# A change to a kernel

A Trainium2 kernel in raw Bass. Each change is traced through the code before it is run; then its result is given, and at the end why.

## The inputs

From the reference program:

~~~python
kernel_name = 'mk_conv_seq_d4_conv_nchw256_r2_d023ee'
~~~

The reference program's inputs, by name, type and shape:

~~~text
x: float32 [4, 128, 32, 32]
L0_conv_w_conv: float32 [64, 128]
L0_conv_w_gap: float32 [128, 128]
L1_conv_q_w: float32 [16, 128]
L1_conv_q_b: float32 [16]
L1_conv_q_g: float32 [16]
L1_conv_q_beta: float32 [16]
L1_conv_q_mean: float32 [16]
L1_conv_q_var: float32 [16]
L1_conv_k_w: float32 [16, 128]
L1_conv_k_b: float32 [16]
L1_conv_k_g: float32 [16]
L1_conv_k_beta: float32 [16]
L1_conv_k_mean: float32 [16]
L1_conv_k_var: float32 [16]
L1_conv_v_w: float32 [128, 128]
L1_conv_v_b: float32 [128]
L1_conv_v_g: float32 [128]
L1_conv_v_beta: float32 [128]
L1_conv_v_mean: float32 [128]
L1_conv_v_var: float32 [128]
L1_conv_gamma: float32 [1]
L2_conv_wa: float32 [16, 128]
L2_conv_ga: float32 [16]
L2_conv_ba: float32 [16]
L2_conv_ma: float32 [16]
L2_conv_va: float32 [16]
L2_conv_ws: float32 [16, 128]
L2_conv_gs: float32 [16]
L2_conv_bs: float32 [16]
L2_conv_ms: float32 [16]
L2_conv_vs: float32 [16]
L2_conv_gama: float32 [1]
L3_conv_w_in: float32 [16, 128]
L3_conv_w_out: float32 [128, 16]
~~~

## The kernel

This version passes the check below. Parts that the changes do not touch are left out, as marked.

~~~python
from contextlib import ExitStack
import numpy as np
import concourse.bass as bass
from concourse import mybir
ALU = mybir.AluOpType
ACT = mybir.ActivationFunctionType
AX = mybir.AxisListType
F32 = mybir.dt.float32
F32R = mybir.dt.float32r
BF16 = mybir.dt.bfloat16
P = 128
B, C, H, W = 4, 128, 32, 32
N = H * W
HALF = N // 2
CH = N // P
POOL = 8
HID = C // 8
G = 32
KS3 = 3 * G
WIN = P + 2 * W
WPAD = 256
M = 16
BM = B * M
NBINS = 90
EPS = 1e-5
Q, K, A_, S_, V = range(5)
RING = 3
L0_HEAD = [("split", 0), ("gap", 0), ("gate", 0), ("val0", 0)]
def l0_chunk(i):
    s = [("gram", i)]
    if i >= 1:
        s += [("norm0", i - 1), ("mix", i - 1)]
    return s
# ... lines 34 to 36 left out
SCORES = [[("score", i)] for i in range(CH)]
ATTEND = [[("scoreT", j)] + ([("attend", j - 1)] if j else []) for j in range(CH)]
# ... lines 39 to 43 left out
L12_ALL = (L1_HEAD + sum(SCORES, []) + [("shift1", 0)] + sum(ATTEND, [])
           + [("attend", CH - 1), ("x2", 0)] + L2_HEAD + sum(L2_MID, []) + L2_TAIL)
def steady():
    s = L1_HEAD + L0_HEAD
    for i in range(CH):
        s = s + SCORES[i] + (L0_CHUNKS[i // 2] if i % 2 == 0 else [])
    s = s + [("shift1", 0)] + L0_CHUNKS[4]
    for j in range(CH):
        s = s + ATTEND[j]
    s = s + [("attend", CH - 1), ("x2", 0)] + L0_CHUNKS[5] + L2_HEAD
    rest = [[("near", 0), ("near", 1)], [("chan", 0)], L0_CHUNKS[6], [("shift2", 0), ("chanT", 0)],
            L0_CHUNKS[7], [("nearT", 0), ("nearT", 1)], L0_TAIL[:2], [("xkeep", 0), ("join", 0)], L0_TAIL[2:], L2_TAIL]
    return s + sum(rest, [])
STEADY = steady()
USES_TILE = {"gap", "gate", "val0", "gram", "qproj", "kproj", "val1", "score", "shift1", "scoreT",
             "aproj", "sproj", "x2T", "near", "chan", "shift2", "chanT", "nearT", "xproj"}
def tiles_of(schedule):
    return {s: n for n, s in enumerate(x for x in schedule if x[0] in USES_TILE)}
T_FIRST, T_STEADY, T_LAST = tiles_of(L0_ALL), tiles_of(STEADY), tiles_of(L12_ALL)
class Phase:
    def __init__(self, schedule, tiles, a, b, base, turn, per_turn):
        self.schedule, self.tiles, self.a, self.b = schedule, tiles, a, b
        self.base, self.turn, self.per_turn = base, turn, per_turn
    def slot(self, step):
        return (self.base + self.tiles[step]) % 2
    def used(self, step):
        return self.turn * (self.per_turn // 2) + (self.base + self.tiles[step]) // 2
def phases(engine):
    n1, n2 = len(T_FIRST), len(T_STEADY)
    assert n2 % 2 == 0
    yield Phase(L0_ALL, T_FIRST, 0, None, 0, 0, 0)
    if UNROLL:
        for t in range(B - 1):
            yield Phase(STEADY, T_STEADY, t + 1, t, n1, t, n2)
    else:
        with engine.Fori(0, B - 1) as t:
            yield Phase(STEADY, T_STEADY, t + 1, t, n1, t, n2)
    yield Phase(L12_ALL, T_LAST, None, B - 1, n1 + n2 * (B - 1), 0, 0)
UNROLL = False
def conv_seq(nc, x, rows_w, rows_p, scal, wg_t, w_conv, win_t, wout_t, ident_in, near_in, chain_in,
             flip_in, cas_in, bins_in, region_in, gains_in, out):
    with ExitStack() as ctx:
        def sb(name, shape, dt=F32):
            return ctx.enter_context(nc.sbuf_tensor(name, shape, dt))
        def sem(name):
            return ctx.enter_context(nc.semaphore(name))
        tile = [ctx.enter_context(nc.psum_tensor(f"tile{i}", [P, N], F32)) for i in range(2)]
        acc0 = ctx.enter_context(nc.psum_tensor("acc0", [P, N], F32))
        acc1 = ctx.enter_context(nc.psum_tensor("acc1", [P, N], F32))
# ... lines 93 to 100 left out
        near = sb("near", [P, 3, WIN])
# ... lines 102 to 121 left out
        bias = sb("bias", [P, 5])
# ... lines 123 to 144 left out
        full = sb("full", [KS3, 2, N])
        v1 = sb("v1", [P, CH, P])
        nmax1 = sb("nmax1", [P, CH])
        sum1 = sb("sum1", [P, CH])
        log1 = sb("log1", [P, CH])
        shf = sb("shf", [P, CH])
        shf_h = sb("shf_h", [P, CH], F32R)
        diag = sb("diag", [P, CH, P])
        junk = sb("junk", [P, N], BF16)
        e1 = sb("e1", [P, RING, N])
        x2 = sb("x2", [P, N])
        x2T = sb("x2T", [P, CH, P])
# ... lines 157 to 188 left out
        xe = zneg[0:BM, :]
        yout = x3
        tile_full = [sem(f"tile_full{i}") for i in range(2)]
        tile_free = [sem(f"tile_free{i}") for i in range(2)]
        names = """x_first_in x_rest_in weights_in const_in cas_in std_ready small_dve bias_ready wfold_ready wT_full wT_ready
            masks_ready diag_zero
            xh_ready xl_ready pooled_ready gapT_ready gate_h_ready gate_ready v0_ready
# ... lines 196 to 205 left out
        @block.sync
        def _(sp):
            for b in range(B):
                sp.dma_start(xin[:, b, :], x[b]).then_inc(s["x_rest_in" if b else "x_first_in"], 16)
                if b == 0:
                    for dst, src in ((ident, ident_in), (wgT, wg_t), (wc, w_conv), (rp, rows_p), (rw, rows_w),
# ... lines 212 to 225 left out
        def _(pe):
            def mm(o, lhsT, rhs, start, stop, skip=False):
                return nc.tensor.matmul(o, lhsT, rhs, start=start, stop=stop, skip_group_check=skip)
            pe.wait_ge(s["weights_in"], 16 * 6)
# ... lines 230 to 235 left out
            for ph in phases(pe):
                a, b = ph.a, ph.b
                def begin(step):
                    pe.wait_ge(tile_free[ph.slot(step)], ph.used(step))
                    return tile[ph.slot(step)]
                def end(step, ins):
                    ins.then_inc(tile_full[ph.slot(step)], 1)
                for step in ph.schedule:
                    name, i = step
# ... lines 245 to 249 left out
                    elif name == "gate":
                        pe.wait_ge(s["gapT_ready"], a + 1)
                        t = begin(step)
                        end(step, mm(t[:, 0:P], wc[:], gapT[:], True, True))
                    elif name == "val0":
                        pe.wait_ge(s["gate_ready"], a + 1)
                        pe.wait_ge(s["xl_ready"], a + 1)
                        t = begin(step)
# ... lines 258 to 272 left out
                    elif name == "mix":
                        pe.wait_ge(s["e0_ready"], a * CH + i + 1)
                        pe.wait_ge(s["v0n_ready"], a * CH + i + 1)
                        if i == 0:
                            pe.wait_ge(s["x1_ready"], a)
                        for h in range(2):
                            hc = slice(h * HALF, (h + 1) * HALF)
                            last = mm(acc0[:, hc], v0n[:, i, :], e0[:, i % RING, hc], i == 0, i == CH - 1)
                        last.then_inc(s["e0_used"], 1)
                        if i == CH - 1:
                            pass
                    elif name in ("qproj", "kproj", "aproj", "sproj"):
                        k = {"qproj": Q, "kproj": K, "aproj": A_, "sproj": S_}[name]
                        src = x1 if k in (Q, K) else x2
                        pe.wait_ge(s["x1_ready" if k in (Q, K) else "x2_ready"], b + 1)
                        t = begin(step)
                        for h in range(2):
# ... lines 290 to 292 left out
                    elif name == "val1":
                        pe.wait_ge(s["x1_ready"], b + 1)
                        t = begin(step)
                        for u in range(CH):
# ... lines 297 to 299 left out
                    elif name == "score":
                        pe.wait_ge(s["q_ready"], b + 1)
                        pe.wait_ge(s["k_ready"], b + 1)
                        t = begin(step)
                        for h in range(2):
# ... lines 305 to 307 left out
                    elif name in ("shift1", "shift2"):
                        pe.wait_ge(s["diag_ready"], 2 * b + (1 if name == "shift1" else 2))
                        t = begin(step)
                        for u in range(CH):
                            last = nc.tensor.transpose(t[0:KS3, u * P:(u + 1) * P], diag[:, u, 0:KS3], ident[:])
                        end(step, last)
                    elif name == "scoreT":
                        pe.wait_ge(s["qs2_ready"], 2 * b + 1)
                        t = begin(step)
                        for h in range(2):
# ... lines 318 to 320 left out
                    elif name == "attend":
                        pe.wait_ge(s["e1_ready"], b * CH + i + 1)
                        pe.wait_ge(s["v1_ready"], b + 1)
                        if i == 0:
                            pe.wait_ge(s["zelu_ready"], b)
                        for h in range(2):
                            hc = slice(h * HALF, (h + 1) * HALF)
                            last = mm(acc1[:, hc], v1[:, i, :], e1[:, i % RING, hc], i == 0, i == CH - 1)
                        last.then_inc(s["e1_used"], 1)
                    elif name == "x2T":
                        pe.wait_ge(s["x2_ready"], b + 1)
# ... lines 332 to 336 left out
                    elif name == "chan":
                        pe.wait_ge(s["x2T_ready"], b + 1)
                        pe.wait_ge(s["masks_ready"], 3)
                        t = begin(step)
# ... lines 341 to 347 left out
                    elif name in ("near", "nearT"):
# ... lines 349 to 353 left out
                        else:
                            pe.wait_ge(s["qs2_ready"], 2 * b + 2)
                            lhs, rhs = ks, qs2
                        t = begin(step)
# ... lines 358 to 428 left out
        def _(act):
# ... lines 430 to 432 left out
            nc.scalar.activation(wT[:, 0:4, :], acc1[:, 0:4 * P].rearrange("p (k c) -> p k c", k=4),
                                 ACT.Copy).then_inc(s["wT_ready"], 1)
            nc.scalar.activation(wT[:, 4, :], acc0[:, 0:P], ACT.Copy).then_inc(s["wT_ready"], 1)
            for ph in phases(act):
                a, b = ph.a, ph.b
                def take(step):
                    act.wait_ge(tile_full[ph.slot(step)], ph.used(step) + 1)
                    return tile[ph.slot(step)]
                def free(step, ins):
                    ins.then_inc(tile_free[ph.slot(step)], 1)
                for step in ph.schedule:
                    name, i = step
                    if name == "gap":
                        t = take(step)
                        nc.scalar.activation(gapT[:], t[0:POOL * POOL, 0:P], ACT.Relu,
                                             scale=float(POOL * POOL) / N).then_inc(s["gapT_ready"], 1)
                        act.wait_ge(s["gapT_ready"], a + 1)
                        act.sem_inc(tile_free[ph.slot(step)], 1)
                    elif name == "gate":
                        t = take(step)
                        nc.scalar.activation(gate_h[:], t[:, 0:P], ACT.Copy).then_inc(s["gate_h_ready"], 1)
                    elif name == "val0":
                        t = take(step)
                        if True:
                            act.wait_ge(s["v0n_ready"], a * CH)
                        nc.scalar.activation(v0[:].rearrange("p u c -> p (u c)"), t[:, :],
                                             ACT.Copy).then_inc(s["v0_ready"], 1)
                        act.wait_ge(s["v0_ready"], a + 1)
                        act.sem_inc(tile_free[ph.slot(step)], 1)
                    elif name == "gram":
                        t = take(step)
                        act.wait_ge(s["nmax0_ready"], a * CH + i + 1)
                        act.wait_ge(s["e0_used"], a * CH + max(i - RING + 1, 0))
                        nc.scalar.activation(e0[:, i % RING, :], t[:, :], ACT.Exp, bias=nmax0[:, i:i + 1],
                                             accum_out=sum0[:, i:i + 1]).then_inc(s["e0_ready"], 1)
                        act.wait_ge(s["e0_ready"], a * CH + i + 1)
                        act.sem_inc(tile_free[ph.slot(step)], 1)
                    elif name in ("qproj", "kproj"):
                        k = Q if name == "qproj" else K
                        t = take(step)
                        act.wait_ge(s["bias_ready"], 2)
                        if k == Q:
                            act.wait_ge(s["qs2_ready"], 2 * b)
                        nc.scalar.activation((qs if k == Q else ks)[:], t[0:KS3, :], ACT.Identity,
                                             bias=bias[0:KS3, k:k + 1]).then_inc(s["hi_ready"], 1)
                    elif name in ("aproj", "sproj"):
                        k = A_ if name == "aproj" else S_
                        t = take(step)
                        if k == A_:
                            act.wait_ge(s["e1_ready"], (b + 1) * CH)
                        nc.scalar.activation((qs if k == A_ else ks)[:], t[0:KS3, :], ACT.Relu,
                                             bias=bias[0:KS3, k:k + 1]).then_inc(s["hi_ready"], 1)
                    elif name == "val1":
                        t = take(step)
                        act.wait_ge(s["e1_used"], b * CH)
                        nc.scalar.activation(v1[:].rearrange("p u c -> p (u c)"), t[:, :],
                                             ACT.Copy).then_inc(s["v1_ready"], 1)
                        act.wait_ge(s["v1_ready"], b + 1)
                        act.sem_inc(tile_free[ph.slot(step)], 1)
                    elif name == "score":
                        t = take(step)
                        act.wait_ge(s["nmax1_ready"], b * (CH + 2) + i + 1)
                        nc.scalar.activation(junk[:], t[:, :], ACT.Exp, bias=nmax1[:, i:i + 1],
                                             accum_out=sum1[:, i:i + 1]).then_inc(s["sum1_ready"], 1)
                        act.wait_ge(s["sum1_ready"], b * 2 * CH + i + 1)
                        act.sem_inc(tile_free[ph.slot(step)], 1)
                    elif name in ("shift1", "shift2"):
                        r = 1 if name == "shift1" else 2
                        act.wait_ge(s["sum1_ready"], b * 2 * CH + CH * r)
                        nc.scalar.activation(log1[:], sum1[:], ACT.Ln).then_inc(s["log1_ready"], 1)
                    elif name == "scoreT":
                        t = take(step)
                        act.wait_ge(s["e1_used"], b * CH + max(i - RING + 1, 0))
                        nc.scalar.activation(e1[:, i % RING, :], t[:, :], ACT.Exp).then_inc(s["e1_ready"], 1)
                        act.wait_ge(s["e1_ready"], b * CH + i + 1)
                        act.sem_inc(tile_free[ph.slot(step)], 1)
                    elif name == "x2T":
                        t = take(step)
                        act.wait_ge(s["acc1_full"], b)
                        nc.scalar.activation(x2T[:].rearrange("p u c -> p (u c)"), t[:, :],
                                             ACT.Copy).then_inc(s["x2T_ready"], 1)
                        act.wait_ge(s["x2T_ready"], b + 1)
                        act.sem_inc(tile_free[ph.slot(step)], 1)
                    elif name == "xkeep":
                        act.wait_ge(s["x2_ready"], b + 1)
                        act.wait_ge(s["x3s_ready"], b)
                        nc.scalar.activation(xkeep[:], x2[:], ACT.Identity, scale=keep[:], bias=ngama[:]
                                             ).then_inc(s["xkeep_ready"], 1)
                    elif name == "chan":
                        t = take(step)
                        act.wait_ge(s["nmaxc_ready"], b + 1)
                        nc.scalar.activation(ec[:], t[:, 0:P], ACT.Exp, bias=nmaxc[:], accum_out=sumc[:]
                                             ).then_inc(s["ec_ready"], 1)
                        act.wait_ge(s["ec_ready"], b + 1)
                        act.sem_inc(tile_free[ph.slot(step)], 1)
                    elif name == "chanT":
                        t = take(step)
                        nc.scalar.activation(ecT[:], t[:, 0:P], ACT.Copy).then_inc(s["ecT_ready"], 1)
                        act.wait_ge(s["ecT_ready"], b + 1)
                        act.sem_inc(tile_free[ph.slot(step)], 1)
                    elif name == "near":
                        t = take(step)
                        act.wait_ge(s["nmax1_ready"], b * (CH + 2) + CH + i + 1)
                        if i == 0:
                            act.wait_ge(s["shf_ready"], 2 * b + 1)
                        for u in range(4 * i, 4 * i + 4):
                            nc.scalar.activation(junk[:, (u % 4) * WPAD:(u % 4) * WPAD + WIN], t[:, (u % 4) * WPAD:(u % 4) * WPAD + WIN], ACT.Exp,
                                                 bias=nmax1[:, u:u + 1], accum_out=sum1[:, u:u + 1]
                                                 ).then_inc(s["sum1_ready"], 1)
                        act.wait_ge(s["sum1_ready"], b * 2 * CH + CH + 4 * i + 4)
                        act.sem_inc(tile_free[ph.slot(step)], 1)
                    elif name == "nearT":
                        t = take(step)
                        tv = t[:, :].rearrange("p (u w) -> p u w", w=WPAD)[:, :, 0:WIN]
                        nc.scalar.activation(e2[:, 4 * i:4 * i + 4, :], tv, ACT.Exp).then_inc(s["e2_ready"], 1)
                        act.wait_ge(s["e2_ready"], 2 * b + i + 1)
                        act.sem_inc(tile_free[ph.slot(step)], 1)
                    elif name == "x3":
                        act.wait_ge(s["zneg_ready"], b + 1)
                        nc.scalar.activation(zexp[:], zneg[:], ACT.Exp).then_inc(s["zexp_ready"], 1)
            act.wait_ge(s["hart_full"], 1)
            nc.scalar.activation(power[:].rearrange("p j m -> p (j m)"), acc0[:, 0:HALF],
# ... lines 555 to 564 left out
        def _(dve):
            vec = nc.vector
            par = [rp[:, :, i] for i in range(6)]
            dve.wait_ge(s["weights_in"], 16 * 6)
            vec.tensor_scalar(var[:], par[4], EPS, None, ALU.add).then_inc(s["small_dve"], 1)
            dve.wait_ge(s["std_ready"], 1)
            small = [1]
            def link(ins):
                small[0] += 1
                ins.then_inc(s["small_dve"], 1)
                dve.wait_ge(s["small_dve"], small[0])
            link(vec.reciprocal(rstd[:], std[:]))
# ... lines 577 to 583 left out
            link(vec.tensor_tensor(dev3[:], dev2[:], par[2], ALU.add))
            vec.tensor_tensor(bias[:], dev3[:], par[5], ALU.add).then_inc(s["bias_ready"], 1)
            link(vec.tensor_tensor(scale[:, V:V + 1], scale[:, V:V + 1], sc[:, 0:1], ALU.mult))
            link(vec.tensor_tensor(vb[:], dev3[:, V:V + 1], sc[:, 0:1], ALU.mult))
# ... lines 588 to 594 left out
            for ph in phases(dve):
                a, b = ph.a, ph.b
                def take(step):
                    dve.wait_ge(tile_full[ph.slot(step)], ph.used(step) + 1)
                    return tile[ph.slot(step)]
                for step in ph.schedule:
                    name, i = step
                    if name == "split":
                        if isinstance(a, int) and a == 0:
                            dve.wait_ge(s["x_first_in"], 16)
                        else:
                            dve.wait_ge(s["x_rest_in"], 16 * (B - 1))
                            dve.wait_ge(s["e0_used"], a * CH)
                        xa = xin[:, a, :]
                        vec.tensor_copy(xh[:], xa).then_inc(s["xh_ready"], 1)
# ... lines 610 to 614 left out
                    elif name == "gate":
                        t = take(step)
                        dve.wait_ge(s["gate_h_ready"], a + 1)
                        vec.tensor_tensor(gate_l[:], t[:, 0:P], gate_h[:].bitcast(F32),
                                          ALU.subtract).then_inc(s["gate_ready"], 1)
                        dve.wait_ge(s["gate_ready"], a + 1)
                        dve.sem_inc(tile_free[ph.slot(step)], 1)
                    elif name == "gram":
                        t = take(step)
                        vec.tensor_reduce(nmax0[:, i:i + 1], t[:, :], AX.X, ALU.max,
                                          negate=True).then_inc(s["nmax0_ready"], 1)
                    elif name == "norm0":
                        dve.wait_ge(s["e0_ready"], a * CH + i + 1)
                        dve.wait_ge(s["v0_ready"], a + 1)
                        vec.reciprocal(rec0[:, i:i + 1], sum0[:, i:i + 1]).then_inc(s["rec0_ready"], 1)
                        dve.wait_ge(s["rec0_ready"], a * CH + i + 1)
                        vec.tensor_scalar(v0n[:, i, :], v0[:, i, :], rec0[:, i:i + 1], None,
                                          ALU.mult).then_inc(s["v0n_ready"], 1)
                    elif name == "x1":
                        dve.wait_ge(s["e0_used"], (a + 1) * CH)
                        vec.tensor_tensor(x1[:], acc0[:, :], xin[:, a, :], ALU.add).then_inc(s["x1_ready"], 1)
                    elif name in ("qproj", "kproj"):
                        k = Q if name == "qproj" else K
# ... lines 638 to 641 left out
                        vec.scalar_tensor_tensor(out=dst, in0=t[r, :], scalar=bias[r, k:k + 1],
                                                 in1=dst.bitcast(F32), op0=ALU.add, op1=ALU.subtract
                                                 ).then_inc(s["q_ready" if k == Q else "k_ready"], 1)
                        dve.wait_ge(s["q_ready" if k == Q else "k_ready"], b + 1)
                        dve.sem_inc(tile_free[ph.slot(step)], 1)
                    elif name in ("aproj", "sproj"):
                        k = A_ if name == "aproj" else S_
                        r = slice(2 * G, 3 * G) if k == A_ else slice(G, 2 * G)
                        dst = (qs if k == A_ else ks)[r, :]
                        t = take(step)
                        dve.wait_ge(s["hi_ready"], 4 * b + 3 + (k == S_))
                        vec.tensor_scalar(full[r, k - A_, :], t[r, :], bias[r, k:k + 1], 0.0, ALU.add,
                                          ALU.max).then_inc(s["full_ready"], 1)
                        dve.wait_ge(s["full_ready"], 2 * b + 1 + (k == S_))
                        dve.sem_inc(tile_free[ph.slot(step)], 1)
                        vec.tensor_tensor(dst, full[r, k - A_, :], dst.bitcast(F32), ALU.subtract
                                          ).then_inc(s["a_ready" if k == A_ else "s_ready"], 1)
                    elif name == "score":
                        t = take(step)
                        vec.tensor_reduce(nmax1[:, i:i + 1], t[:, :], AX.X, ALU.max,
                                          negate=True).then_inc(s["nmax1_ready"], 1)
                    elif name in ("shift1", "shift2"):
                        n = 2 * b + (1 if name == "shift1" else 2)
                        dve.wait_ge(s["log1_ready"], n)
                        vec.tensor_tensor(shf[:], nmax1[:], log1[:], ALU.subtract).then_inc(s["shf_ready"], 1)
                        dve.wait_ge(s["shf_ready"], n)
                        vec.tensor_copy(shf_h[:], shf[:]).then_inc(s["shf_h_ready"], 1)
# ... lines 669 to 676 left out
                        t = take(step)
                        vec.tensor_tensor(qs2[:], t[0:KS3, :], qs[:].bitcast(F32), ALU.add
                                          ).then_inc(s["qs2_ready"], 1)
                        dve.wait_ge(s["qs2_ready"], n)
                        dve.sem_inc(tile_free[ph.slot(step)], 1)
                    elif name == "x2":
                        dve.wait_ge(s["e1_used"], (b + 1) * CH)
                        vec.scalar_tensor_tensor(out=x2[:], in0=acc1[:, :], scalar=vb[:], in1=x1[:],
                                                 op0=ALU.add, op1=ALU.add).then_inc(s["x2_ready"], 1)
                    elif name == "near":
                        t = take(step)
                        tv = t[:, :].rearrange("p (u w) -> p u w", w=WPAD)[:, :, 0:WIN]
                        vec.tensor_reduce(nmax1[:, 4 * i:4 * i + 4], tv, AX.X, ALU.max,
                                          negate=True).then_inc(s["nmax1_ready"], 1)
                    elif name == "chan":
                        t = take(step)
                        vec.tensor_reduce(nmaxc[:], t[:, 0:P], AX.X, ALU.max, negate=True
                                          ).then_inc(s["nmaxc_ready"], 1)
                        dve.wait_ge(s["ec_ready"], b + 1)
                        vec.reciprocal(recc[:], sumc[:]).then_inc(s["recc_ready"], 1)
                        dve.wait_ge(s["recc_ready"], b + 1)
                        vec.tensor_scalar(ecn[:], ec[:], recc[:], None, ALU.mult).then_inc(s["ecn_ready"], 1)
                    elif name == "x3":
                        dve.wait_ge(s["acc1_full"], b + 1)
                        vec.tensor_scalar(zneg[:], acc1[:, :], 0.0, None, ALU.min).then_inc(s["zneg_ready"], 1)
                        dve.wait_ge(s["zexp_ready"], b + 1)
                        vec.scalar_tensor_tensor(out=zelu[:], in0=acc1[:, :], scalar=0.0, in1=zexp[:],
                                                 op0=ALU.max, op1=ALU.add).then_inc(s["zelu_ready"], 1)
                        dve.wait_ge(s["zelu_ready"], b + 1)
                        dve.wait_ge(s["xkeep_ready"], b + 1)
                        dve.wait_ge(s["x3_ready"], b)
                        vec.scalar_tensor_tensor(out=x3s[:], in0=zelu[:], scalar=sc[:, 1:2], in1=xkeep[:],
                                                 op0=ALU.mult, op1=ALU.add).then_inc(s["x3s_ready"], 1)
                    elif name == "xproj":
                        t = take(step)
                        vec.tensor_copy(xp[:, :, bass.ds(b * M, M)] if not isinstance(b, int)
                                        else xp[:, :, b * M:(b + 1) * M],
                                        t[:, 0:CH * M].rearrange("p (u m) -> p u m", m=M)
                                        ).then_inc(s["xp_ready"], 1)
                        dve.wait_ge(s["xp_ready"], b + 1)
                        dve.sem_inc(tile_free[ph.slot(step)], 1)
            dve.wait_ge(s["flip_full"], 1)
            dve.wait_ge(s["power_ready"], 1)
            vec.tensor_tensor(both[:].rearrange("p j m -> p (j m)"), acc1[:, 0:HALF],
# ... lines 721 to 724 left out
            count = [0]
            def step(ins):
                count[0] += 1
                ins.then_inc(s["pick"], 1)
                dve.wait_ge(s["pick"], count[0])
            NB = NBINS
            step(vec.memset(en[:], 0.0))
# ... lines 732 to 752 left out
            dve.wait_ge(s["masks_ready"], 4)
            def first_of_max(vals, top, hit, key, low, pick):
                step(vec.tensor_reduce(top, vals, AX.X, ALU.max))
                step(vec.tensor_scalar(hit, vals, top, None, ALU.is_equal))
                step(vec.tensor_tensor(key, hit, ramp[:], ALU.mult))
                step(vec.tensor_reduce(low, key, AX.X, ALU.min))
                step(vec.tensor_scalar(pick, ramp[:], low, None, ALU.is_equal))
# ... lines 760 to 805 left out
                        gp.tensor_copy(x3[:, b, :], x3s[:]).then_inc(s["x3_ready"], 1)
# ... lines 807 to 810 left out
    turn = (np.outer(kh, kh) + np.outer(kw, kw)) % H
    ang = 2 * np.pi * np.arange(H) / H
    cas = ((np.cos(ang) + np.sin(ang)) / H)[turn].astype(f)
    order = idx.reshape(P, CH).T
# ... lines 815 to 844 left out
    near = np.full((P, 3, WIN), -9e15, f)
# ... lines 846 to 851 left out
def _edges():
    f = np.float32
    inner = np.arange(NBINS, dtype=f) * (f(1) / f(NBINS) * f(np.pi))
    return np.concatenate([inner, np.array([np.pi], f)])
# ... lines 856 to 875 left out
def kernel(**inputs):
# ... lines 877 to 892 left out
    for name, v in data.items():
        v = _np.ascontiguousarray(v)
        arrays["in_" + name] = v
        args[name] = nc.dram_tensor("in_" + name, v.shape, _mybir.dt.from_np(v.dtype), kind="ExternalInput").ap()
    args["out"] = nc.dram_tensor("out_0", (B, C, N), _mybir.dt.float32, kind="ExternalOutput").ap()
# ... lines 898 to 901 left out
~~~

## The check

Each version is built for the chip and then run in the instruction-level simulator with its race detector on. The run must end, and the outputs must be finite and agree with the reference within bounds. A version can fail by a data race, a semaphore race, a deadlock, NaN or inf, wrong values, a read of memory that it has not written, or a refusal by the build. The simulator fills memory that was never written with NaN and refuses most reads of bytes that still belong to an earlier tile. The race detector takes semaphore waits and drains, with what follows from them, as order. Queue order serves between TensorE's matmuls and transposes, except in the row-tile case below; on another engine it does not order a compute instruction's write after an earlier compute instruction's read, whatever the distance. It also counts as data races, when nothing orders them, two engines on one PSUM bank and 32-partition quadrant, reads included; two matmuls from different row tiles of one tiling mode into one bank and quadrant; and two Pool instructions in which different Q7 cores both read or both write the same 16 partitions, the cores being counted from each operand's start partition. A wait on an engine's compute instruction covers its earlier compute instructions. Most reads of SBUF or PSUM bytes last written under another tensor's name are refused, padding included.

## Change 1, to the kernel above

~~~diff
--- before.py
+++ after.py
@@ -60,10 +60,33 @@
 def tiles_of(schedule):
     return {s: n for n, s in enumerate(x for x in schedule if x[0] in USES_TILE)}
 T_FIRST, T_STEADY, T_LAST = tiles_of(L0_ALL), tiles_of(STEADY), tiles_of(L12_ALL)
+LAST_READER = {"gap": ("gapT_ready", "a", 1, lambda i: 1), "gate": ("gate_ready", "a", 1, lambda i: 1),
+               "val0": ("v0_ready", "a", 1, lambda i: 1), "gram": ("e0_ready", "a", CH, lambda i: i + 1),
+               "qproj": ("q_ready", "b", 1, lambda i: 1), "kproj": ("k_ready", "b", 1, lambda i: 1),
+               "val1": ("v1_ready", "b", 1, lambda i: 1), "score": ("sum1_ready", "b", 2 * CH, lambda i: i + 1),
+               "shift1": ("qs2_ready", "b", 2, lambda i: 1), "shift2": ("qs2_ready", "b", 2, lambda i: 2),
+               "scoreT": ("e1_ready", "b", CH, lambda i: i + 1), "aproj": ("full_ready", "b", 2, lambda i: 1),
+               "sproj": ("full_ready", "b", 2, lambda i: 2), "x2T": ("x2T_ready", "b", 1, lambda i: 1),
+               "chan": ("ec_ready", "b", 1, lambda i: 1), "chanT": ("ecT_ready", "b", 1, lambda i: 1),
+               "near": ("sum1_ready", "b", 2 * CH, lambda i: CH + 4 * i + 4),
+               "nearT": ("e2_ready", "b", 2, lambda i: i + 1), "xproj": ("xp_ready", "b", 1, lambda i: 1)}
 class Phase:
-    def __init__(self, schedule, tiles, a, b, base, turn, per_turn):
+    def __init__(self, schedule, tiles, a, b, base, turn, per_turn, before=None):
         self.schedule, self.tiles, self.a, self.b = schedule, tiles, a, b
-        self.base, self.turn, self.per_turn = base, turn, per_turn
+        self.base, self.turn, self.per_turn, self.before = base, turn, per_turn, before
+    def freed(self, step):
+        n = self.tiles[step] - 2
+        a, b = self.a, self.b
+        order = list(self.tiles)
+        if n < 0:
+            if self.before is None:
+                return None, 0
+            order = list(self.before)
+            a = self.b if self.a is None else self.a - 1
+            b = None if self.b is None else self.b - 1
+        name, i = order[n]
+        sem, which, per_image, at = LAST_READER[name]
+        return sem, (a if which == "a" else b) * per_image + at(i)
     def slot(self, step):
         return (self.base + self.tiles[step]) % 2
     def used(self, step):
@@ -72,14 +95,13 @@
     n1, n2 = len(T_FIRST), len(T_STEADY)
     assert n2 % 2 == 0
     yield Phase(L0_ALL, T_FIRST, 0, None, 0, 0, 0)
-    if UNROLL:
-        for t in range(B - 1):
-            yield Phase(STEADY, T_STEADY, t + 1, t, n1, t, n2)
-    else:
-        with engine.Fori(0, B - 1) as t:
-            yield Phase(STEADY, T_STEADY, t + 1, t, n1, t, n2)
-    yield Phase(L12_ALL, T_LAST, None, B - 1, n1 + n2 * (B - 1), 0, 0)
-UNROLL = False
+    yield Phase(STEADY, T_STEADY, 1, 0, n1, 0, n2, T_FIRST)
+    with engine.Fori(1, B - 1) as t:
+        yield Phase(STEADY, T_STEADY, t + 1, t, n1, t, n2, T_STEADY)
+    yield Phase(L12_ALL, T_LAST, None, B - 1, n1 + n2 * (B - 1), 0, 0, T_STEADY)
+def wait_past(engine, sem, count):
+    if not (isinstance(count, int) and count <= 0):
+        engine.wait_ge(sem, count)
 def conv_seq(nc, x, rows_w, rows_p, scal, wg_t, w_conv, win_t, wout_t, ident_in, near_in, chain_in,
              flip_in, cas_in, bins_in, region_in, gains_in, out):
     with ExitStack() as ctx:
@@ -150,7 +172,7 @@
         shf = sb("shf", [P, CH])
         shf_h = sb("shf_h", [P, CH], F32R)
         diag = sb("diag", [P, CH, P])
-        junk = sb("junk", [P, N], BF16)
+        junk = sb("junk", [P, 2, N], BF16)
         e1 = sb("e1", [P, RING, N])
         x2 = sb("x2", [P, N])
         x2T = sb("x2T", [P, CH, P])
@@ -189,7 +211,6 @@
         xe = zneg[0:BM, :]
         yout = x3
         tile_full = [sem(f"tile_full{i}") for i in range(2)]
-        tile_free = [sem(f"tile_free{i}") for i in range(2)]
         names = """x_first_in x_rest_in weights_in const_in cas_in std_ready small_dve bias_ready wfold_ready wT_full wT_ready
             masks_ready diag_zero
             xh_ready xl_ready pooled_ready gapT_ready gate_h_ready gate_ready v0_ready
@@ -236,7 +257,9 @@
             for ph in phases(pe):
                 a, b = ph.a, ph.b
                 def begin(step):
-                    pe.wait_ge(tile_free[ph.slot(step)], ph.used(step))
+                    last_reader, count = ph.freed(step)
+                    if last_reader:
+                        pe.wait_ge(s[last_reader], count)
                     return tile[ph.slot(step)]
                 def end(step, ins):
                     ins.then_inc(tile_full[ph.slot(step)], 1)
@@ -274,13 +297,11 @@
                         pe.wait_ge(s["e0_ready"], a * CH + i + 1)
                         pe.wait_ge(s["v0n_ready"], a * CH + i + 1)
                         if i == 0:
-                            pe.wait_ge(s["x1_ready"], a)
+                            wait_past(pe, s["x1_ready"], a)
                         for h in range(2):
                             hc = slice(h * HALF, (h + 1) * HALF)
                             last = mm(acc0[:, hc], v0n[:, i, :], e0[:, i % RING, hc], i == 0, i == CH - 1)
                         last.then_inc(s["e0_used"], 1)
-                        if i == CH - 1:
-                            pass
                     elif name in ("qproj", "kproj", "aproj", "sproj"):
                         k = {"qproj": Q, "kproj": K, "aproj": A_, "sproj": S_}[name]
                         src = x1 if k in (Q, K) else x2
@@ -322,7 +343,7 @@
                         pe.wait_ge(s["e1_ready"], b * CH + i + 1)
                         pe.wait_ge(s["v1_ready"], b + 1)
                         if i == 0:
-                            pe.wait_ge(s["zelu_ready"], b)
+                            wait_past(pe, s["zelu_ready"], b)
                         for h in range(2):
                             hc = slice(h * HALF, (h + 1) * HALF)
                             last = mm(acc1[:, hc], v1[:, i, :], e1[:, i % RING, hc], i == 0, i == CH - 1)
@@ -433,46 +454,38 @@
             nc.scalar.activation(wT[:, 0:4, :], acc1[:, 0:4 * P].rearrange("p (k c) -> p k c", k=4),
                                  ACT.Copy).then_inc(s["wT_ready"], 1)
             nc.scalar.activation(wT[:, 4, :], acc0[:, 0:P], ACT.Copy).then_inc(s["wT_ready"], 1)
+            act.preload_act_table_set("natural_log_exp_and_others")
             for ph in phases(act):
                 a, b = ph.a, ph.b
                 def take(step):
                     act.wait_ge(tile_full[ph.slot(step)], ph.used(step) + 1)
                     return tile[ph.slot(step)]
-                def free(step, ins):
-                    ins.then_inc(tile_free[ph.slot(step)], 1)
                 for step in ph.schedule:
                     name, i = step
                     if name == "gap":
                         t = take(step)
                         nc.scalar.activation(gapT[:], t[0:POOL * POOL, 0:P], ACT.Relu,
                                              scale=float(POOL * POOL) / N).then_inc(s["gapT_ready"], 1)
-                        act.wait_ge(s["gapT_ready"], a + 1)
-                        act.sem_inc(tile_free[ph.slot(step)], 1)
                     elif name == "gate":
                         t = take(step)
                         nc.scalar.activation(gate_h[:], t[:, 0:P], ACT.Copy).then_inc(s["gate_h_ready"], 1)
                     elif name == "val0":
                         t = take(step)
-                        if True:
-                            act.wait_ge(s["v0n_ready"], a * CH)
+                        wait_past(act, s["v0n_ready"], a * CH)
                         nc.scalar.activation(v0[:].rearrange("p u c -> p (u c)"), t[:, :],
                                              ACT.Copy).then_inc(s["v0_ready"], 1)
-                        act.wait_ge(s["v0_ready"], a + 1)
-                        act.sem_inc(tile_free[ph.slot(step)], 1)
                     elif name == "gram":
                         t = take(step)
                         act.wait_ge(s["nmax0_ready"], a * CH + i + 1)
-                        act.wait_ge(s["e0_used"], a * CH + max(i - RING + 1, 0))
+                        wait_past(act, s["e0_used"], a * CH + max(i - RING + 1, 0))
                         nc.scalar.activation(e0[:, i % RING, :], t[:, :], ACT.Exp, bias=nmax0[:, i:i + 1],
                                              accum_out=sum0[:, i:i + 1]).then_inc(s["e0_ready"], 1)
-                        act.wait_ge(s["e0_ready"], a * CH + i + 1)
-                        act.sem_inc(tile_free[ph.slot(step)], 1)
                     elif name in ("qproj", "kproj"):
                         k = Q if name == "qproj" else K
                         t = take(step)
                         act.wait_ge(s["bias_ready"], 2)
                         if k == Q:
-                            act.wait_ge(s["qs2_ready"], 2 * b)
+                            wait_past(act, s["qs2_ready"], 2 * b)
                         nc.scalar.activation((qs if k == Q else ks)[:], t[0:KS3, :], ACT.Identity,
                                              bias=bias[0:KS3, k:k + 1]).then_inc(s["hi_ready"], 1)
                     elif name in ("aproj", "sproj"):
@@ -484,38 +497,31 @@
                                              bias=bias[0:KS3, k:k + 1]).then_inc(s["hi_ready"], 1)
                     elif name == "val1":
                         t = take(step)
-                        act.wait_ge(s["e1_used"], b * CH)
+                        wait_past(act, s["e1_used"], b * CH)
                         nc.scalar.activation(v1[:].rearrange("p u c -> p (u c)"), t[:, :],
                                              ACT.Copy).then_inc(s["v1_ready"], 1)
-                        act.wait_ge(s["v1_ready"], b + 1)
-                        act.sem_inc(tile_free[ph.slot(step)], 1)
                     elif name == "score":
                         t = take(step)
                         act.wait_ge(s["nmax1_ready"], b * (CH + 2) + i + 1)
-                        nc.scalar.activation(junk[:], t[:, :], ACT.Exp, bias=nmax1[:, i:i + 1],
+                        wait_past(act, s["sum1_ready"], b * 2 * CH + i - 1)
+                        nc.scalar.activation(junk[:, i % 2, :], t[:, :], ACT.Exp, bias=nmax1[:, i:i + 1],
                                              accum_out=sum1[:, i:i + 1]).then_inc(s["sum1_ready"], 1)
-                        act.wait_ge(s["sum1_ready"], b * 2 * CH + i + 1)
-                        act.sem_inc(tile_free[ph.slot(step)], 1)
                     elif name in ("shift1", "shift2"):
                         r = 1 if name == "shift1" else 2
                         act.wait_ge(s["sum1_ready"], b * 2 * CH + CH * r)
                         nc.scalar.activation(log1[:], sum1[:], ACT.Ln).then_inc(s["log1_ready"], 1)
                     elif name == "scoreT":
                         t = take(step)
-                        act.wait_ge(s["e1_used"], b * CH + max(i - RING + 1, 0))
+                        wait_past(act, s["e1_used"], b * CH + max(i - RING + 1, 0))
                         nc.scalar.activation(e1[:, i % RING, :], t[:, :], ACT.Exp).then_inc(s["e1_ready"], 1)
-                        act.wait_ge(s["e1_ready"], b * CH + i + 1)
-                        act.sem_inc(tile_free[ph.slot(step)], 1)
                     elif name == "x2T":
                         t = take(step)
-                        act.wait_ge(s["acc1_full"], b)
+                        wait_past(act, s["acc1_full"], b)
                         nc.scalar.activation(x2T[:].rearrange("p u c -> p (u c)"), t[:, :],
                                              ACT.Copy).then_inc(s["x2T_ready"], 1)
-                        act.wait_ge(s["x2T_ready"], b + 1)
-                        act.sem_inc(tile_free[ph.slot(step)], 1)
                     elif name == "xkeep":
                         act.wait_ge(s["x2_ready"], b + 1)
-                        act.wait_ge(s["x3s_ready"], b)
+                        wait_past(act, s["x3s_ready"], b)
                         nc.scalar.activation(xkeep[:], x2[:], ACT.Identity, scale=keep[:], bias=ngama[:]
                                              ).then_inc(s["xkeep_ready"], 1)
                     elif name == "chan":
@@ -523,30 +529,23 @@
                         act.wait_ge(s["nmaxc_ready"], b + 1)
                         nc.scalar.activation(ec[:], t[:, 0:P], ACT.Exp, bias=nmaxc[:], accum_out=sumc[:]
                                              ).then_inc(s["ec_ready"], 1)
-                        act.wait_ge(s["ec_ready"], b + 1)
-                        act.sem_inc(tile_free[ph.slot(step)], 1)
                     elif name == "chanT":
                         t = take(step)
                         nc.scalar.activation(ecT[:], t[:, 0:P], ACT.Copy).then_inc(s["ecT_ready"], 1)
-                        act.wait_ge(s["ecT_ready"], b + 1)
-                        act.sem_inc(tile_free[ph.slot(step)], 1)
                     elif name == "near":
                         t = take(step)
                         act.wait_ge(s["nmax1_ready"], b * (CH + 2) + CH + i + 1)
+                        act.wait_ge(s["sum1_ready"], b * 2 * CH + CH + 4 * i)
                         if i == 0:
                             act.wait_ge(s["shf_ready"], 2 * b + 1)
                         for u in range(4 * i, 4 * i + 4):
-                            nc.scalar.activation(junk[:, (u % 4) * WPAD:(u % 4) * WPAD + WIN], t[:, (u % 4) * WPAD:(u % 4) * WPAD + WIN], ACT.Exp,
+                            nc.scalar.activation(junk[:, i, (u % 4) * WPAD:(u % 4) * WPAD + WIN], t[:, (u % 4) * WPAD:(u % 4) * WPAD + WIN], ACT.Exp,
                                                  bias=nmax1[:, u:u + 1], accum_out=sum1[:, u:u + 1]
                                                  ).then_inc(s["sum1_ready"], 1)
-                        act.wait_ge(s["sum1_ready"], b * 2 * CH + CH + 4 * i + 4)
-                        act.sem_inc(tile_free[ph.slot(step)], 1)
                     elif name == "nearT":
                         t = take(step)
                         tv = t[:, :].rearrange("p (u w) -> p u w", w=WPAD)[:, :, 0:WIN]
                         nc.scalar.activation(e2[:, 4 * i:4 * i + 4, :], tv, ACT.Exp).then_inc(s["e2_ready"], 1)
-                        act.wait_ge(s["e2_ready"], 2 * b + i + 1)
-                        act.sem_inc(tile_free[ph.slot(step)], 1)
                     elif name == "x3":
                         act.wait_ge(s["zneg_ready"], b + 1)
                         nc.scalar.activation(zexp[:], zneg[:], ACT.Exp).then_inc(s["zexp_ready"], 1)
@@ -617,8 +616,6 @@
                         dve.wait_ge(s["gate_h_ready"], a + 1)
                         vec.tensor_tensor(gate_l[:], t[:, 0:P], gate_h[:].bitcast(F32),
                                           ALU.subtract).then_inc(s["gate_ready"], 1)
-                        dve.wait_ge(s["gate_ready"], a + 1)
-                        dve.sem_inc(tile_free[ph.slot(step)], 1)
                     elif name == "gram":
                         t = take(step)
                         vec.tensor_reduce(nmax0[:, i:i + 1], t[:, :], AX.X, ALU.max,
@@ -642,8 +639,6 @@
                         vec.scalar_tensor_tensor(out=dst, in0=t[r, :], scalar=bias[r, k:k + 1],
                                                  in1=dst.bitcast(F32), op0=ALU.add, op1=ALU.subtract
                                                  ).then_inc(s["q_ready" if k == Q else "k_ready"], 1)
-                        dve.wait_ge(s["q_ready" if k == Q else "k_ready"], b + 1)
-                        dve.sem_inc(tile_free[ph.slot(step)], 1)
                     elif name in ("aproj", "sproj"):
                         k = A_ if name == "aproj" else S_
                         r = slice(2 * G, 3 * G) if k == A_ else slice(G, 2 * G)
@@ -653,7 +648,6 @@
                         vec.tensor_scalar(full[r, k - A_, :], t[r, :], bias[r, k:k + 1], 0.0, ALU.add,
                                           ALU.max).then_inc(s["full_ready"], 1)
                         dve.wait_ge(s["full_ready"], 2 * b + 1 + (k == S_))
-                        dve.sem_inc(tile_free[ph.slot(step)], 1)
                         vec.tensor_tensor(dst, full[r, k - A_, :], dst.bitcast(F32), ALU.subtract
                                           ).then_inc(s["a_ready" if k == A_ else "s_ready"], 1)
                     elif name == "score":
@@ -677,8 +671,6 @@
                         t = take(step)
                         vec.tensor_tensor(qs2[:], t[0:KS3, :], qs[:].bitcast(F32), ALU.add
                                           ).then_inc(s["qs2_ready"], 1)
-                        dve.wait_ge(s["qs2_ready"], n)
-                        dve.sem_inc(tile_free[ph.slot(step)], 1)
                     elif name == "x2":
                         dve.wait_ge(s["e1_used"], (b + 1) * CH)
                         vec.scalar_tensor_tensor(out=x2[:], in0=acc1[:, :], scalar=vb[:], in1=x1[:],
@@ -704,7 +696,7 @@
                                                  op0=ALU.max, op1=ALU.add).then_inc(s["zelu_ready"], 1)
                         dve.wait_ge(s["zelu_ready"], b + 1)
                         dve.wait_ge(s["xkeep_ready"], b + 1)
-                        dve.wait_ge(s["x3_ready"], b)
+                        wait_past(dve, s["x3_ready"], b)
                         vec.scalar_tensor_tensor(out=x3s[:], in0=zelu[:], scalar=sc[:, 1:2], in1=xkeep[:],
                                                  op0=ALU.mult, op1=ALU.add).then_inc(s["x3s_ready"], 1)
                     elif name == "xproj":
@@ -713,8 +705,6 @@
                                         else xp[:, :, b * M:(b + 1) * M],
                                         t[:, 0:CH * M].rearrange("p (u m) -> p u m", m=M)
                                         ).then_inc(s["xp_ready"], 1)
-                        dve.wait_ge(s["xp_ready"], b + 1)
-                        dve.sem_inc(tile_free[ph.slot(step)], 1)
             dve.wait_ge(s["flip_full"], 1)
             dve.wait_ge(s["power_ready"], 1)
             vec.tensor_tensor(both[:].rearrange("p j m -> p (j m)"), acc1[:, 0:HALF],
~~~

### Trace

1. Diff in order.
   - Table `LAST_READER`; `Phase.freed` and its `before` argument.
   - `phases`: trip t=0 peeled, then `Fori(1, B-1)`; `UNROLL` gone; `wait_past` added.
   - `junk` becomes [P, 2, N] BF16; `tile_free` removed.
   - PE `begin` waits on the last reader's semaphore; `mix` and `attend` use `wait_past`.
   - ACT: table preload, self-waits and `tile_free` increments removed, new `sum1_ready` waits in `score` and `near`, several waits turned into `wait_past`.
   - DVE: self-waits on `gate_ready`, `q_ready`/`k_ready`, `qs2_ready`, `xp_ready` removed; `x3_ready` becomes `wait_past`.

2. Does `freed` name the tile two earlier? `slot` is (base + n) % 2. T_FIRST holds gap, gate, val0 and eight grams: n1 = 11. In phase 1, n = -2 and -1 give None, and gram 0 (tile 3) waits for gate, `gate_ready` >= 1. In the peeled trip base is 11, tile 0 is global 11, slot 1; `order[-2]` is T_FIRST[9] = gram 6, slot 1, with a = 1-1 = 0, so `e0_ready` >= 7. Tile 1 waits for gram 7, count 8. Both match.

3. Trips t=1 and t=2: `before` is T_STEADY, a-1 = t, b-1 = t-1, the values of the preceding trip. n2 is even by the assertion, so slots agree. Last phase: self.a is None, so a = self.b = 3 and b = 2; the t=2 trip had a=3, b=2. Its remaining tiles are all of kind "b", so no None is multiplied. `used` with turn 0 gives n1-based counts, with turn t adds t*n2/2, as before. The indexing closes.

4. Is each named reader really the last? gram: DVE reduces and raises `nmax0_ready`, ACT waits for it and raises `e0_ready`. score: the same through `nmax1_ready` to `sum1_ready`. near: `sum1_ready` at 16b+8+4i+4, the fourth Exp. chan: `nmaxc_ready`, then `ec_ready`. gate: ACT raises `gate_h_ready`, DVE waits and raises `gate_ready`. aproj/sproj: DVE waits `hi_ready` at 4b+3 or 4b+4, then raises `full_ready` at 2b+1 or 2b+2. shift1/2: only DVE reads, `qs2_ready` 2b+1 and 2b+2. gap, val0, val1, scoreT, x2T, chanT, nearT: ACT alone; xproj: DVE alone. For qproj/kproj the DVE wait on `hi_ready` lies in lines left out and is not in the diff. Every count equals the one in a removed or surviving self-wait on that semaphore. PE therefore gets the same release as through `tile_free`, and two engines are not put onto one bank together.

5. Can PE or a waiter deadlock? PE's wait for tile n needs work on tile n-2, exactly the old dependency, signalled by the reading instruction rather than a later increment. Readers still wait `tile_full` at `used`+1. No new cycle. Each semaphore in the table is raised in the printed code by one engine in queue order, so no second engine's increment can meet a wait.

6. `junk` write after write on ACT. Before, each score waited for itself. Now score i writes half i%2 after `sum1_ready` >= 16b+i-1. For b=0: i=0 gives -1 and i=1 gives 0, both skipped, halves fresh; i=2 waits 1, score 0 finished; i=7 waits 6, score 5 finished. For b=1: i=0 waits 15, so seven of the previous image's near Exps are done; the missing one, u=7, wrote half 1, while score 0 writes half 0. i=1 waits 16, covering it. near 0 waits 16b+8: all scores done. Its four writes begin at 0, 256, 512, 768 and are WIN = 128+64 = 192 wide: disjoint. near 1 uses half 1 after 16b+12. Closed by these waits.

7. `sum1` overwrites: near 0 follows the Ln of shift1 through `shf_ready` 2b+1, whose DVE producer waited `log1_ready`. Score 0 of the next image follows the Ln of shift2, as DVE waited `log1_ready` 2b+2 before the reduce that raises `nmax1_ready`. `log1` follows the same chains.

8. Other ACT outputs without self-wait.
   - `e0[:, i%3]`: `e0_used` at 8a+i-2 covers mix i-3, and PE's mix had waited for that slot's `e0_ready`. The old `sum0[:, i]` was read before `v0n_ready`, which mix waited on: closed.
   - `e1`: identical with `e1_used`.
   - `v0`: `v0n_ready` 8a; `v1`: `e1_used` 8b.
   - `gapT`, `ecT`, `ks`: their PE readers precede the PE instruction seen by `take`.
   - `x2T`: `acc1_full` b.
   - `ec`: its old DVE reader precedes the reduce behind `nmaxc_ready`.
   - `qs` at qproj: `qs2_ready` 2b, emitted as soon as b >= 1; at aproj the scoreT matmul had waited `qs2_ready` 2b+1.

9. DVE: does `qs2 = t + qs` still see the low part of `qs`, which DVE itself wrote in qproj without a self-wait now? The Trainium skill's VectorE page on the DRAIN says a same-engine read after write is not made safe by the flush. But PE `score` waits `q_ready` >= b+1, its increment of `tile_full` is awaited by DVE's `take`, and only later comes `qs2`. Closed transitively. The write of `qs[r]` after the `qs2` read is behind `hi_ready` 4b+3, whose ACT producer follows `qs2_ready`. For the next qproj, ACT waited `qs2_ready`; the matching DVE line is among those left out and untouched.

10. More DVE state: `gate_l` is not read on DVE in the printed lines, and PE's val0 waits `gate_ready`. Rewriting `shf` follows the `take` of the previous shift, which PE issued after `diag_ready`. `rec0[:, i]` follows its old reader via `v0n_ready`, mix, `e0_used`, ACT, `e0_ready`. `x1` rewritten after DVE's x2 read: `x2_ready`, then PE projections, then `take`. `xp` is written in disjoint columns; its readers after the loop are left out.

11. Skipped waits: `wait_past` drops only integer counts at or below 0, always met. In the Fori t >= 1, so register counts are never negative. Peeled `split` has a=1, so it still waits 48 and `e0_used` 8. `xproj` takes the integer slice at b=0.

12. Preload: Exp and Ln share `natural_log_exp_and_others` by the Trainium skill's ScalarE page; relu, copy and identity are filler in every set. So the values hold; the page also says the back end places a load where needed, so an earlier Sqrt does no harm. Whether the method exists on the builder is not shown. `junk` grows 2 KiB per partition; the total cannot be formed. Left-out lines might name `UNROLL`, `tile_free` or `junk`; nothing printed shows it.

13. Weighing: no fault found. The riskiest new access is score's write to `junk[:, i % 2, :]` behind work still in flight, closed by `wait_past(act, s["sum1_ready"], b * 2 * CH + i - 1)`; next is DVE's read of `qs`, closed by PE's wait on `q_ready`. What remains is the preload call and unseen lines. The forecast is a pass.

Verdict before the run: it passes the check (chance of passing: 85 in 100).

### Result

The version passed the check.

## Why change 1 passed

A near version failed with a data race:

~~~text
RaceCondition: Single-core race (core 0)
READ(full) without proper synchronization with prior op WRITE(full) which is DVE instruction #86, but this READ is only synchronized with DVE instructions through #85.
Prior Instruction I-2193 : DVE TensorScalarPtr wait:S[hi_ready]>=3 out=[dt.float32@full_set+131072:[[2048, 32], [1, 1024]]] in=[dt.float32@tile0_set+65536:[[1024, 32], [1, 1024]], dt.float32@bias_set+322:[[5, 32], [1, 1]], 0] op0=AluOpType.add reverse0=False op1=AluOpType.max reverse1=False apply_transpose=False is_tensor_scalar_addr=False is_scalar_tensor_tensor=False is_tensor_tensor_scan=False negate_second_output=False  update:S[full_ready]++1
[cut]
~~~

From that version to this one:

~~~diff
--- before.py
+++ after.py
@@ -455,4 +455,5 @@
                                  ACT.Copy).then_inc(s["wT_ready"], 1)
             nc.scalar.activation(wT[:, 4, :], acc0[:, 0:P], ACT.Copy).then_inc(s["wT_ready"], 1)
+            act.preload_act_table_set("natural_log_exp_and_others")
             for ph in phases(act):
                 a, b = ph.a, ph.b
@@ -647,4 +648,5 @@
                         vec.tensor_scalar(full[r, k - A_, :], t[r, :], bias[r, k:k + 1], 0.0, ALU.add,
                                           ALU.max).then_inc(s["full_ready"], 1)
+                        dve.wait_ge(s["full_ready"], 2 * b + 1 + (k == S_))
                         vec.tensor_tensor(dst, full[r, k - A_, :], dst.bitcast(F32), ALU.subtract
                                           ).then_inc(s["a_ready" if k == A_ else "s_ready"], 1)
~~~

The easiest place to break was `aproj`/`sproj` on DVE. `vec.tensor_scalar(full[r, k - A_, :], ...)` writes 1024 elements per partition. The very next DVE instruction, `vec.tensor_tensor(dst, full[r, k - A_, :], ...)`, reads them. The change deletes `dve.sem_inc(tile_free[ph.slot(step)], 1)` there but keeps `dve.wait_ge(s["full_ready"], 2 * b + 1 + (k == S_))`, which guards this read as well as the old release.

The near version lacks that wait. Its message names the write: `hi_ready` >= 3 and bias column 2 give `aproj` at b = 0, and offset 131072 with rows of 2048 gives partition 64, that is 2*G. The READ is ordered only through DVE #85, while the WRITE is #86. The reader is not printed; likely it is that `tensor_tensor`.

The deciding rule is in the message and in the Trainium skill's VectorE page: queue order and DRAIN do not make a same-engine read-after-write safe. The other removed DVE self-waits whose readers are printed have no such adjacent reader. The table preload also differs between the versions, but it does not touch `full`.

On a chip. No chip run of this version is shown, and a pass in the simulator leaves that open.

The trace in hindsight. The forecast was right. Steps 4 to 6 carry most of it: the release counts and the `junk` waits recount correctly. The real gap is `full`: step 4 calls the `full_ready` wait "surviving" only as a count for PE, and step 9 tests DVE read-after-write for `qs` alone, so the adjacent write and read of `full` were never examined. The low part of `qs` written in `aproj` and read by the second `qs2` was not traced either; PE's `near` wait is partly left out. Steps 2, 4, 9 and 10 lean on lines left out (`L0_ALL`, the `qproj` wait, the next `qproj`, the `diag_ready` producer). The pass settles the builder's acceptance of `preload_act_table_set`, the space for `junk`, and leftover names.

To carry over. When release increments are stripped from behind self-waits, check for each wait whether the next instruction on the same VectorE queue reads what the awaited one wrote; keep the wait where it does, as with `full_ready`.
